# A change to a kernel

A Trainium2 kernel in raw Bass. Each change is traced through the code before it is run; then its result is given, and at the end why.

## The inputs

From the reference program:

~~~python
kernel_name = 'mk_seq_preln_d1_jaxref_r4_00af31'
~~~

The reference program's inputs, by name, type and shape:

~~~text
L0_attn_x: float32 [4, 2048, 256]
L0_attn_Wq: float32 [256, 256]
L0_attn_bq: float32 [256]
L0_attn_Wk: float32 [256, 256]
L0_attn_bk: float32 [256]
L0_attn_Wv: float32 [256, 256]
L0_attn_bv: float32 [256]
L0_attn_Wo: float32 [256, 256]
L0_attn_bo: float32 [256]
L0_ffn_W_r: float32 [256, 256]
L0_ffn_W_k: float32 [256, 256]
L0_ffn_W_v: float32 [256, 256]
L0_ffn_mu_r: float32 [256]
L0_ffn_mu_k: float32 [256]
~~~

## The kernel

This version passes the check below. Parts that the changes do not touch are left out, as marked.

~~~python
from contextlib import ExitStack
import concourse.bass as bass
from concourse import mybir
F32 = mybir.dt.float32
BF16 = mybir.dt.bfloat16
I32 = mybir.dt.int32
ALU = mybir.AluOpType
ACT = mybir.ActivationFunctionType
AX = mybir.AxisListType
P = 128
B, N, C, H = 4, 2048, 256, 16
D = C // H
KH = C // P
TB = 512
TT = TB // P
BLOCKS = B * N // TB
BPB = N // TB
G = 4
UNITS = B * H // G
QB = N // TB
ITS = UNITS * QB
CH = N // P
KB = N // TB
PARTS = 3
PAIRS = ((0, 0), (1, 0), (2, 0), (0, 1), (1, 1), (0, 2))
# ... lines 26 to 31 stand in the diff
DMA = 16
class Steps:
    CREDIT = 2
    def __init__(self, sem, names):
        self.sem, self.names = sem, names
    def start(self, eng):
        eng.sem_inc(self.sem, self.CREDIT * len(self.names))
    def done(self, ins):
        ins.then_inc(self.sem, 1)
    def done_alone(self, eng):
        eng.sem_inc(self.sem, 1)
    def value(self, block, name):
        return (block + self.CREDIT) * len(self.names) + self.names.index(name) + 1
    def wait(self, eng, block, name):
        eng.wait_ge(self.sem, self.value(block, name))
LN_STEPS = ([f"stats{t}" for t in range(TT)] + ["all stats"] + [f"meanvar{t}" for t in range(TT)] +
            ["eps", "shift", "seed"] + [f"newton{n}{s}" for n in range(3) for s in "abc"] +
            [f"norm{t}" for t in range(TT)])
def settle(eng, sem):
    eng.sem_inc(sem, 1)
def layernorm(dve, steps, blk, x, xn, stats, mv, w, ready=None):
    ve, half, y, t, z = (w[:, n, :] for n in range(5))
    for n in range(TT):
        if ready:
            steps.wait(dve, blk, ready[n])
        steps.done(dve.bn_stats(stats[:, n, :], x[:, n, :]))
    steps.wait(dve, blk, f"stats{TT - 1}")
# ... lines 59 to 61 left out
    steps.wait(dve, blk, f"meanvar{TT - 1}")
    steps.done(dve.tensor_scalar(ve, mv[:, :, 1], EPS, None, ALU.add))
    steps.wait(dve, blk, "eps")
    steps.done(dve.tensor_scalar(half.bitcast(I32), ve.bitcast(I32), 1, None, ALU.logical_shift_right))
    steps.wait(dve, blk, "shift")
    steps.done(dve.tensor_scalar(y.bitcast(I32), half.bitcast(I32), -1.0, RSQRT_SEED, ALU.mult, ALU.add))
    last = "seed"
    for n in range(3):
        steps.wait(dve, blk, last)
        steps.done(dve.tensor_tensor(t, y, y, ALU.mult))
        steps.wait(dve, blk, f"newton{n}a")
        steps.done(dve.scalar_tensor_tensor(out=z, in0=t, scalar=-0.5, in1=ve, op0=ALU.mult, op1=ALU.mult))
        steps.wait(dve, blk, f"newton{n}b")
        steps.done(dve.scalar_tensor_tensor(out=y, in0=z, scalar=1.5, in1=y, op0=ALU.add, op1=ALU.mult))
        last = f"newton{n}c"
    steps.wait(dve, blk, last)
    for n in range(TT):
        steps.done(dve.tensor_scalar(xn[:, n, :], x[:, n, :], mv[:, n, 0:1], y[:, n:n + 1],
                                     ALU.subtract, ALU.mult))
def make_identity(pool, ident, sem):
    pool.memset(ident[:, :], 0.0).then_inc(sem, 1)
# ... lines 83 to 89 stand in the diff
        def sem(name):
            return ctx.enter_context(nc.semaphore(name))
        ident = sb("p_ident", [P, P], F32)
        w_sb = {n: sb(f"p_w{n}", [P, KH, C], F32) for n in "qkv"}
        bias = {n: sb(f"p_b{n}", [P, KH], F32) for n in "qk"}
        x_sb = [sb(f"p_x{s}", [P, TT, C], F32) for s in range(2)]
        xn = [sb(f"p_xn{s}", [P, TT, C], F32) for s in range(2)]
        xnT = [sb(f"p_xnT{s}", [P, KH, TB], F32) for s in range(2)]
        full = [sb(f"p_full{s}", [P, 4, TB], F32) for s in range(2)]
        rest = [sb(f"p_rest{s}", [P, 4, TB], F32) for s in range(2)]
        parts = [sb(f"p_parts{s}", [P, 4, PARTS, TB], BF16) for s in range(2)]
        v_sb = [sb(f"p_v{s}", [P, TT, C], F32) for s in range(2)]
        stats = sb("p_stats", [P, TT, 6], F32)
        mv = sb("p_mv", [P, TT, 2], F32)
        work = sb("p_work", [P, 5, TT], F32)
        s_w = sem("p_s_w")
# ... lines 106 to 112 stand in the diff
        pt = Steps(sem("p_s_pt"), ["turned0", "turned1"])
# ... lines 114 to 127 stand in the diff
                for n in range(4):
                    sp.dma_start(v_d[seq * 4 + n, :, bass.ds(tb * TT, TT), :],
                                 v_sb[s][:, :, n * G * D:(n + 1) * G * D]).then_inc(s_wr[s], DMA)
                for j, (n, h) in enumerate(jobs):
                    spl.wait(sp, blk, f"part2_{n}{h}")
                    settle(sp, s_gate)
                    dst = (q_d[blk, h] if n == "q" else
                           k_d[seq, h, :, :, bass.ds(tb * TB, TB)])
# ... lines 136 to 142 stand in the diff
                sp.dma_start(bias[n][:, :], src).then_inc(s_w, DMA)
            with sp.Fori(0, BLOCKS // 2 - 1) as turn:
                for s in range(2):
# ... lines 146 to 157 stand in the diff
        @block.vector
        def _(dve):
            ln.start(dve)
            spl.start(dve)
            def norm(blk, s, turn):
                dve.wait_ge(s_x[s], DMA * (turn + 1))
                layernorm(dve, ln, blk, x_sb[s], xn[s], stats, mv, work)
            def pair(turn, last):
                for s in range(2):
# ... lines 167 to 169 left out
                    for j, (n, h) in enumerate(jobs):
                        av.wait(dve, blk, f"part0_{n}{h}")
# ... lines 172 to 183 left out
        def _(te):
            pe.start(te)
            pt.start(te)
            te.wait_ge(s_id, 2)
            def turned(blk, s):
                act.wait(te, blk - 1, "xnT1")
                for t in range(TT):
                    ln.wait(te, blk, f"norm{t}")
# ... lines 192 to 196 left out
            def pair(turn, last):
                for s in range(2):
                    blk = turn * 2 + s
                    act.wait(te, blk, "xnT1")
                    for j, (n, h) in enumerate(jobs):
                        av.wait(te, blk - 1, f"part0_{n}{h}")
# ... lines 203 to 208 left out
                    av.wait(te, blk - 1, "v1")
# ... lines 210 to 217 left out
            te.wait_ge(s_w, DMA * 5)
# ... lines 219 to 222 left out
        def _(ac):
            act.start(ac)
            av.start(ac)
            ac.wait_ge(s_w, DMA * 5)
            def keep_turned(blk, s):
                for h in range(KH):
                    pt.wait(ac, blk, f"turned{h}")
                    act.done(ac.copy(xnT[s][:, h, :], psum[:, h, :]))
# ... lines 231 to 237 stand in the diff
                                              bias=bias[n][:, h:h + 1]))
                        av.done(ac.activation(parts[s][:, j, 0, :], psum[:, 2 + j, :], ACT.Identity,
                                              bias=bias[n][:, h:h + 1]))
                    if not (last and s):
                        keep_turned(blk + 1, 1 - s)
                    for t in range(0, TT, 2):
                        pe.wait(ac, blk, f"v{t // 2}")
                        av.done(ac.copy(v_sb[s][:, t:t + 2, :].rearrange("p t c -> p (t c)"),
                                        psum[:, 6 + t // 2, :]))
            keep_turned(0, 0)
# ... lines 248 to 254 stand in the diff
    NRING, TURN_AT, TURN_KB = 3, CH - AHEAD + 2, 2
    SLOTS = CH * KB + 2
    FIRST = LEAD * KB + 2
    with ExitStack() as ctx:
        def sb(name, shape, dt):
# ... lines 260 to 271 stand in the diff
        m_rest = sb("a_mrest", [P, G * TT], F32)
        m_parts = sb("a_mparts", [P, PARTS, G * TT], BF16)
# ... lines 274 to 282 stand in the diff
        s_sp = sem("a_s_sp")
        s_mx = sem("a_s_mx")
        s_ch = sem("a_s_ch")
# ... lines 286 to 295 stand in the diff
            return it + 1 + late, (c + AHEAD) % CH
        TURN = TURN_AT * KB + TURN_KB
        def slot(it, n):
            return FIRST + SLOTS * it + n, RING + (FIRST + n) % NRING
        def tile(it, c, kb):
            n = c * KB + kb
            return slot(it, n + 2 * (n >= TURN))
        SKIPPED = TURN - (CH - AHEAD) * KB
        BEFORE = range(-AHEAD, CH)
# ... lines 305 to 336 stand in the diff
                    sp.dma_start(num_d[bass.ds(head * D, D), bass.ds(seq * N + qb * TB, TB)],
                                 o_sb[row:row + D, :]).then_inc(s_out, DMA)
                    sp.dma_start(den_d[seq, bass.ds(head, 1), bass.ds(qb * TB, TB)],
                                 o_sb[row + D:row + D + 1, :]).then_inc(s_out, DMA)
# ... lines 341 to 383 stand in the diff
            pool.wait_ge(s_one, 1)
            pool.memset(v_st[:, :, :, D:D + 1], 1.0).then_inc(s_one, 1)
            for u in range(2):
                pool.wait_ge(s_one, 2 + u)
                pool.memset(ks[SR:MR, u, :, :], 1.0).then_inc(s_one, 1)
            pool.wait_ge(s_one, 4)
            def copy_v(it, c):
                pool.tensor_copy(v_st[:, c, :, 0:D],
                                 v_in[:, (it // QB) % 2, c, :].rearrange("p (g d) -> p g d", g=G)
                                 ).then_inc(s_vc, 1)
            pool.wait_ge(s_v, V_INC * G)
            for c in range(CH):
                copy_v(0, c)
            with pool.Fori(0, ITS - 1) as it:
                for c in range(CH):
                    if c in (0, CH - CH // G):
# ... lines 400 to 409 stand in the diff
                    for half in range(2):
                        ac.wait_ge(s_st, it * 2 * CH + 2 * c + half + 1)
                        ac.activation(p_sb[:, c % 2, 2 * half:2 * half + 2, :],
                                      psum[:, ST + 2 * half:ST + 2 * half + 2, :], ACT.Exp,
                                      scale=SCALE).then_inc(s_exp, 1)
# ... lines 415 to 420 stand in the diff
                if k:
# ... lines 422 to 434 stand in the diff
                dve.wait_ge(s_mr, M_INC * (it + 1) + DMA)
                dve.tensor_copy(m_rows[:, :], psum[0:PARTS * G * TT, bank, 0:P // 2].bitcast(BF16)
                                ).then_inc(s_mx, 2)
            def body(it, steps):
                for c in steps:
                    for kb in range(KB):
# ... lines 441 to 443 left out
                        if (c, kb) == (CH - AHEAD, 0):
                            dve.wait_ge(s_ch, (it + 1) * CHAIN + 1)
                        dve.wait_ge(s_sp, n + 1)
                        dve.tensor_reduce(mx[:, stream(it, c)[1], kb:kb + 1], psum[:, bank, :], AX.X, ALU.max
                                          ).then_inc(s_mx, 1)
                        if c == CH - AHEAD:
# ... lines 450 to 455 stand in the diff
            body(ITS - 2, range(CH - AHEAD))
            for k in range(1, CHAIN):
                chain(ITS - 2, k)
# ... lines 459 to 464 stand in the diff
                te.wait_ge(s_exp, it * 2 * CH + 2 * c + half + 1)
                for g in range(2 * half, 2 * half + 2):
                    mm = te.matmul(psum[:, ST + g, :], ks[0:MR, (it // QB) % 2, g, c * P:(c + 1) * P],
                                   qs[0:MR, it % QRING, g * TB:(g + 1) * TB], start=True, stop=True)
# ... lines 469 to 479 left out
            def turn(it):
                n, bank = slot(it, TURN)
                te.wait_ge(s_ch, CHAIN * (it + 2))
                te.wait_ge(s_mx, n + 1)
                settle(te, s_te)
                te.transpose(psum[0:PARTS * G * TT, bank, 0:P // 2].bitcast(BF16),
                             m_parts[:, :, :].rearrange("p a n -> p (a n)"), ident[:, :]).then_inc(s_sp, 2)
# ... lines 487 to 495 left out
            def body(it, steps):
                te.wait_ge(s_mr, M_INC * (it + 1) + DMA)
                for c in range(CH):
                    pair = stream(it, c)[1]
                    ahead = c < steps
                    if ahead and c == 0:
                        te.wait_ge(s_k, K_INC * (it + G))
                    if ahead and pair == 3 * TT:
                        te.wait_ge(s_k, K_INC * (it + G + 1))
                    if ahead and pair == 0:
                        te.wait_ge(s_q, Q_INC * (it + 3))
# ... lines 507 to 514 left out
                    if ahead:
                        peak(it, c, (2, 3))
                    if c == TURN_AT and 0 < steps < CH:
                        te.wait_ge(s_mx, NRING + slot(it, TURN)[0] - SKIPPED)
# ... lines 519 to 524 stand in the diff
            te.wait_ge(s_q, Q_INC)
            for n in range(G):
                te.wait_ge(s_k, K_INC * (n + 1))
# ... lines 528 to 530 left out
            te.wait_ge(s_q, Q_INC * (QRING - 1))
            for c in range(CH - AHEAD, CH):
                peak(-1, c, range(KB))
            with te.Fori(0, ITS - 2) as it:
# ... lines 535 to 541 stand in the diff
        def sem(name):
            return ctx.enter_context(nc.semaphore(name))
# ... lines 544 to 554 stand in the diff
        xr, xk = two("xr", [P, KH, TB]), two("xk", [P, KH, TB])
# ... lines 556 to 586 stand in the diff
            with eng.Fori(0, B - 1) as seq:
                for n in range(BPB):
                    turn(seq * BPB + n, n)
            for n in range(BPB):
                turn((B - 1) * BPB + n, n)
        def there(blk):
            return not isinstance(blk, int) or blk < BLOCKS
        def uses(blk):
# ... lines 595 to 625 stand in the diff
                sp.dma_start(out_v[blk, :, :, :], y[n % 2][:, :, :]).then_inc(s_out[n % 2], DMA)
            for s in range(2):
# ... lines 628 to 685 stand in the diff
                    vb.wait(ac, blk - 1, "prev")
                    at.done(ac.copy(xT[n % 2][:, k, 1:TB + 1], psum[:, 2 + k, :]))
            def turn(blk, n):
                s = n % 2
                pb_.wait(ac, blk, "k")
                gb.wait(ac, blk - 1, "sq")
                ab.done(ac.activation(kr[:, :, :], psum[:, 4:6, :], ACT.Relu))
                pb_.wait(ac, blk, "r")
                vy.wait(ac, blk - 2, "gated")
                ab.done(ac.activation(gate[s][:, :, :].rearrange("p t c -> p (t c)"),
                                      psum[:, 6:8, :].rearrange("p a c -> p (a c)"), ACT.Sigmoid))
# ... lines 697 to 715 stand in the diff
                gb.wait(dve, blk - 2, "y")
                pf_t.wait(dve, blk - 1, "turned1")
                for b in range(2):
                    pf.wait(dve, blk, ("proj0", "proj")[b])
                    ln.done(dve.tensor_tensor(x1[s][:, 2 * b:2 * b + 2, :].rearrange("p t c -> p (t c)"),
                                              psum[:, b, :],
                                              x_sb[s][:, 2 * b:2 * b + 2, :].rearrange("p t c -> p (t c)"),
                                              ALU.add))
                layernorm(dve, ln, blk, x1[s], xn, stats, mv, work, ready=["x10", "x10", "x11", "x11"])
                at.wait(dve, blk, "xT1")
                if n % BPB == 0:
                    vb.done(dve.memset(xT[s][:, :, 0:1], 0.0))
                else:
                    vb.done(dve.tensor_copy(xT[s][:, :, 0:1], xT[1 - s][:, :, TB:TB + 1]))
                vb.wait(dve, blk, "prev")
                vb.done(dve.tensor_tensor(diff[:, :, :], xT[s][:, :, 1:TB + 1], xT[s][:, :, 0:TB],
                                          ALU.subtract))
                vb.wait(dve, blk, "diff")
                pb_.wait(dve, blk - 2, "r")
                for name, dst, mu in (("xk", xk, "mk"), ("xr", xr, "mr")):
                    for k in range(KH):
                        vb.done(dve.scalar_tensor_tensor(out=dst[s][:, k, :], in0=diff[:, k, :],
                                                         scalar=col[mu][:, k:k + 1], in1=xT[s][:, k, 0:TB],
                                                         op0=ALU.mult, op1=ALU.add))
            def back(blk, n):
                s = n % 2
                pb_.wait(dve, blk, "v")
                ab.wait(dve, blk, "gate")
                dve.wait_ge(s_out[s], DMA * (uses(blk) + 1))
                vy.done(dve.tensor_tensor(y[s][:, :, :].rearrange("p t c -> p (t c)"),
                                          psum[:, 4:6, :].rearrange("p a c -> p (a c)"),
                                          gate[s][:, :, :].rearrange("p t c -> p (t c)"), ALU.mult))
            def turn(blk, n):
                if there(blk + 1):
# ... lines 750 to 761 stand in the diff
                    for k in range(KH):
                        mm = te.matmul(psum[:, bank + t // 2, (t % 2) * C:(t % 2 + 1) * C],
                                       lhsT[:, k, t * P:(t + 1) * P], w[:, k, :],
                                       start=(k == 0), stop=(k == KH - 1))
                    if t == 1 and halves:
                        steps.done(mm)
                steps.done(mm)
            def proj(blk, n):
                af.wait(te, blk, "bias1")
                ln.wait(te, blk - 1, "x11")
                by_token(0, hT[n % 2], w_sb["o"], pf, halves=True)
            def turned(blk, n):
                at.wait(te, blk - 1, "xT1")
                for t in range(TT):
                    ln.wait(te, blk, f"norm{t}")
# ... lines 777 to 781 left out
            def products(blk, n):
                s = n % 2
                vb.wait(te, blk, "xk1")
                vy.wait(te, blk - 1, "gated")
# ... lines 786 to 790 left out
                vb.wait(te, blk, "xr1")
                ab.wait(te, blk - 1, "gate")
# ... lines 793 to 796 left out
            def turn(blk, n):
# ... lines 798 to 805 left out
            turns(te, turn)
def build(nc, a):
    dram = nc.dram_tensor
    q_d = dram("q_parts", (BLOCKS, KH, PARTS, P, TB), BF16).ap()
    k_d = dram("k_parts", (B, KH, PARTS, P, N), BF16).ap()
    v_d = dram("v_rows", (UNITS, P, CH, G * D), F32).ap()
# ... lines 812 to 822 stand in the diff
    import numpy as np
    from concourse.bass_utils import run_bass_kernel_spmd
    turned = {"wqT": L0_attn_Wq, "wkT": L0_attn_Wk, "wvT": L0_attn_Wv, "woT": L0_attn_Wo,
              "fwrT": L0_ffn_W_r, "fwkT": L0_ffn_W_k, "fwvT": L0_ffn_W_v}
    arrays = {n: np.ascontiguousarray(np.asarray(w).T) for n, w in turned.items()}
    columns = {"bq": L0_attn_bq, "bk": L0_attn_bk, "bv": L0_attn_bv, "mu_r": L0_ffn_mu_r, "mu_k": L0_ffn_mu_k}
    arrays.update({n: np.ascontiguousarray(np.asarray(w).reshape(KH, P).T) for n, w in columns.items()})
    arrays.update(x=np.asarray(L0_attn_x), bo=np.asarray(L0_attn_bo))
# ... lines 831 to 836 left out
~~~

## The check

Each version is built for the chip and then run in the instruction-level simulator with its race detector on. The run must end, and the outputs must be finite and agree with the reference within bounds. A version can fail by a data race, a semaphore race, a deadlock, NaN or inf, wrong values, a read of memory that it has not written, or a refusal by the build. The simulator fills memory that was never written with NaN and refuses most reads of bytes that still belong to an earlier tile. The race detector takes semaphore waits and drains, with what follows from them, as order. Queue order serves between TensorE's matmuls and transposes, except in the row-tile case below; on another engine it does not order a compute instruction's write after an earlier compute instruction's read, whatever the distance. It also counts as data races, when nothing orders them, two engines on one PSUM bank and 32-partition quadrant, reads included; two matmuls from different row tiles of one tiling mode into one bank and quadrant; and two Pool instructions in which different Q7 cores both read or both write the same 16 partitions, the cores being counted from each operand's start partition. A wait on an engine's compute instruction covers its earlier compute instructions. Most reads of SBUF or PSUM bytes last written under another tensor's name are refused, padding included.

## Change 1, to the kernel above

~~~diff
--- before.py
+++ after.py
@@ -26,6 +26,8 @@
 SR = len(PAIRS) * D
 MR = SR + PARTS
 QRING = 4
+OUTPUTS = 2 * G
+STORES = 4 + 4
 SCALE = float(D) ** 0.5
 EPS = 1e-5
 RSQRT_SEED = float(0x5F3759DF)
@@ -83,7 +85,121 @@
     pool.wait_ge(sem, 1)
     pool.affine_select(out=ident[:, :], in_=ident[:, :], compare_op=ALU.not_equal, fill=1.0, base=0,
                        pattern=[[-1, P]], channel_multiplier=1).then_inc(sem, 1)
-def stage_project(nc, psum, x, wqT, wkT, wvT, bq, bk, q_d, k_d, v_d):
+class AttendInputs:
+    K_INC, Q_INC, V_INC = DMA * len(PAIRS), DMA * len(PAIRS), DMA
+    def __init__(self, ctx, nc, q_d, k_d, v_d):
+        self.q_d, self.k_d, self.v_d = q_d, k_d, v_d
+        self.ks = ctx.enter_context(nc.sbuf_tensor("a_ks", [MR, 2, G, N], BF16))
+        self.qs = ctx.enter_context(nc.sbuf_tensor("a_qs", [MR, QRING, G * TB], BF16))
+        self.v_in = ctx.enter_context(nc.sbuf_tensor("a_vin", [P, 2, CH, G * D], F32))
+        self.s_k = ctx.enter_context(nc.semaphore("a_s_k"))
+        self.s_q = ctx.enter_context(nc.semaphore("a_s_q"))
+        self.s_v = ctx.enter_context(nc.semaphore("a_s_v"))
+        self.s_wr = [ctx.enter_context(nc.semaphore(f"p_s_wr{s}")) for s in range(2)]
+    def load_k(self, sp, piece):
+        dst = self.ks[:, (piece // G) % 2, piece % G, :]
+        for r, (_, a) in enumerate(PAIRS):
+            sp.dma_start(dst[r * D:(r + 1) * D, :],
+                         self.k_d[piece // H, (piece // (H // KH)) % KH, a,
+                                  bass.ds((piece % (H // KH)) * D, D), :]).then_inc(self.s_k, DMA)
+    def load_q(self, sp, it):
+        seq, grp, qb = it // (G * QB), (it // QB) % G, it % QB
+        src = self.q_d[seq * QB + qb, grp // 2, :, bass.ds((grp % 2) * G * D, G * D), :].rearrange(
+            "a (g d) t -> a d g t", d=D)
+        for r, (a, _) in enumerate(PAIRS):
+            sp.dma_start(self.qs[r * D:(r + 1) * D, it % QRING, :].rearrange("p (g t) -> p g t", g=G),
+                         src[a]).then_inc(self.s_q, DMA)
+    def load_v(self, sp, piece):
+        c = (piece % G) * (CH // G)
+        sp.dma_start(self.v_in[:, (piece // G) % 2, bass.ds(c, CH // G), :],
+                     self.v_d[piece // G, :, bass.ds(c, CH // G), :]).then_inc(self.s_v, DMA)
+    def first(self, sp, n):
+        sp.wait_ge(self.s_k, self.K_INC * n)
+        sp.wait_ge(self.s_q, self.Q_INC * min(n, QRING - 1))
+        sp.wait_ge(self.s_v, self.V_INC * n)
+        self.load_k(sp, n)
+        if n < QRING - 1:
+            self.load_q(sp, n)
+        self.load_v(sp, n)
+class MixInputs:
+    HH = H // KH
+    N_IN = (HH + 2) * KH
+    W = H * N // P
+    NW = 4 + 3 + 1
+    def __init__(self, ctx, nc, x, num_d, den_d, rden_d, bv, woT, bo, wrT, wkT, wvT, mu_r, mu_k):
+        def sb(name, shape):
+            return ctx.enter_context(nc.sbuf_tensor(name, shape, F32))
+        def sem(name):
+            return ctx.enter_context(nc.semaphore(name))
+        def two(name, shape):
+            return [sb(f"m_{name}{s}", shape) for s in range(2)]
+        self.x_v = x.rearrange("b (m t p) c -> (b m) p t c", p=P, t=TT)
+        self.num_d, self.den_d, self.rden_d = num_d, den_d, rden_d
+        self.weights = {"o": woT, "r": wrT, "k": wkT, "v": wvT}
+        self.columns = {"bv": bv, "mr": mu_r, "mk": mu_k}
+        self.bo = bo
+        self.w_sb = {n: sb(f"m_w{n}", [P, KH, C]) for n in "orkv"}
+        self.col = {n: sb(f"m_{n}", [P, KH]) for n in ("bv", "mr", "mk")}
+        self.bo_sb = sb("m_bo", [P, C])
+        self.x_sb = two("x", [P, TT, C])
+        self.num, self.rden, self.hT = (two(n, [P, KH, TB]) for n in ("num", "rden", "hT"))
+        self.den, self.inv = sb("m_den", [P, B, self.W]), sb("m_inv", [P, B, self.W])
+        self.o_sb = sb("a_o", [P, TB])
+        self.s_w, self.s_gate, self.s_inv = sem("m_s_w"), sem("m_s_gate"), sem("m_s_inv")
+        self.s_den, self.s_rden = ([sem(f"m_s_{n}{seq}") for seq in range(B)] for n in ("den", "rden"))
+        self.s_in = [sem(f"m_s_in{s}") for s in range(2)]
+        self.s_num = sem("a_s_out")
+        self.ln = Steps(sem("m_s_ln"), ["x10", "x11"] + LN_STEPS)
+        self.pf = Steps(sem("m_s_pf"), ["proj0", "proj"])
+        self.gf = Steps(sem("m_s_gf"), ["h0", "h1", "xb"])
+        self.af = Steps(sem("m_s_af"), ["bias0", "bias1"])
+    def by_seq(self, t, seq):
+        return t[seq].rearrange("h (a w) -> (h a) w", w=self.W)
+    def load_constants(self, sp):
+        for n, src in self.weights.items():
+            sp.dma_start(self.w_sb[n][:, :, :], src.rearrange("(k p) n -> p k n", p=P)).then_inc(self.s_w, DMA)
+        for n, src in self.columns.items():
+            sp.dma_start(self.col[n][:, :], src).then_inc(self.s_w, DMA)
+        sp.dma_start(self.bo_sb[:, :], self.bo.rearrange("(o c) -> o c", o=1).to_broadcast([P, C])
+                     ).then_inc(self.s_w, DMA)
+    def load_sums(self, sp, seq):
+        sp.dma_start(self.den[:, seq, :], self.by_seq(self.den_d, seq)).then_inc(self.s_den[seq], DMA)
+    def invert(self, dve, seq):
+        dve.wait_ge(self.s_den[seq], DMA)
+        dve.reciprocal(self.inv[:, seq, :], self.den[:, seq, :]).then_inc(self.s_inv, 1)
+    def store_inverse(self, sp, seq):
+        sp.wait_ge(self.s_inv, seq + 1)
+        sp.dma_start(self.by_seq(self.rden_d, seq), self.inv[:, seq, :]).then_inc(self.s_rden[seq], DMA)
+    def load(self, sp, blk, n):
+        s = n % 2
+        self.gf.wait(sp, blk - 2, "xb")
+        self.ln.wait(sp, blk - 2, "x11")
+        settle(sp, self.s_gate)
+        tok = bass.ds(blk * TB, TB)
+        for k in range(KH):
+            sp.dma_start(self.num[s][:, k, :], self.num_d[k * P:(k + 1) * P, tok]).then_inc(self.s_in[s], DMA)
+            for h in range(self.HH):
+                sp.dma_start(self.rden[s][h * D:(h + 1) * D, k, :],
+                             self.rden_d[blk // BPB, k * self.HH + h:k * self.HH + h + 1,
+                                         bass.ds((blk % BPB) * TB, TB)].to_broadcast([D, TB])
+                             ).then_inc(self.s_in[s], DMA)
+            sp.dma_start(self.x_sb[s][:, 2 * k:2 * k + 2, :], self.x_v[blk, :, 2 * k:2 * k + 2, :]
+                         ).then_inc(self.s_in[s], DMA)
+    def heads(self, pool, blk, n):
+        s = n % 2
+        pool.wait_ge(self.s_in[s], DMA * self.N_IN * (blk // 2 + 1))
+        for k in range(KH):
+            self.pf.wait(pool, blk - 2, "proj")
+            self.gf.done(pool.tensor_tensor(self.hT[s][:, k, :], self.num[s][:, k, :],
+                                            self.rden[s][:, k, :], ALU.mult))
+        self.gf.done(pool.tensor_tensor(self.x_sb[s][:, :, :], self.x_sb[s][:, :, :],
+                                        self.bo_sb[:, :].unsqueeze(1).to_broadcast([P, TT, C]), ALU.add))
+    def add_bias(self, ac, blk, n):
+        for k in range(KH):
+            self.gf.wait(ac, blk, f"h{k}")
+            self.af.done(ac.activation(self.hT[n % 2][:, k, :], self.hT[n % 2][:, k, :], ACT.Identity,
+                                       bias=self.col["bv"][:, k:k + 1]))
+def stage_project(nc, psum, x, wqT, wkT, wvT, bq, bk, q_d, k_d, v_d, ahead):
     with ExitStack() as ctx:
         def sb(name, shape, dt):
             return ctx.enter_context(nc.sbuf_tensor(name, shape, dt))
@@ -106,7 +222,7 @@
         s_id = sem("p_s_id")
         s_gate = sem("p_s_gate")
         s_x = [sem(f"p_s_x{s}") for s in range(2)]
-        s_wr = [sem(f"p_s_wr{s}") for s in range(2)]
+        s_wr = ahead.s_wr
         jobs = [("q", 0), ("q", 1), ("k", 0), ("k", 1)]
         ln = Steps(sem("p_s_ln"), LN_STEPS)
         pe = Steps(sem("p_s_pe"), [f"{n}{h}" for n, h in jobs] + ["v0", "v1"])
@@ -114,14 +230,13 @@
         act = Steps(sem("p_s_act"), ["xnT0", "xnT1"])
         av = Steps(sem("p_s_av"), [f"{s}{n}{h}" for n, h in jobs for s in ("full_", "part0_")] + ["v0", "v1"])
         spl = Steps(sem("p_s_spl"), [f"{s}{n}{h}" for n, h in jobs for s in ("rest_", "part1_", "part2_")])
-        PER_SLOT = 4 + 4
         x_v = x.rearrange("b (m t p) c -> (b m) p t c", p=P, t=TT)
         block = ctx.enter_context(nc.Block())
         @block.sync
         def _(sp):
-            def load(s, blk, turn):
+            def load(s, blk):
                 sp.dma_start(x_sb[s][:, :, :], x_v[blk, :, :, :]).then_inc(s_x[s], DMA)
-            def store(s, blk, turn):
+            def store(s, blk):
                 av.wait(sp, blk, "v1")
                 settle(sp, s_gate)
                 seq, tb = blk // BPB, blk % BPB
@@ -136,7 +251,7 @@
                     sp.dma_start(dst.rearrange("a p t -> p a t"), parts[s][:, j, :, :]).then_inc(s_wr[s], DMA)
             for s in range(2):
                 sp.sem_inc(s_wr[s], DMA)
-                load(s, s, 0)
+                load(s, s)
             for n, src in (("q", wqT), ("k", wkT), ("v", wvT)):
                 sp.dma_start(w_sb[n][:, :, :], src.rearrange("(k p) n -> p k n", p=P)).then_inc(s_w, DMA)
             for n, src in (("q", bq), ("k", bk)):
@@ -146,12 +261,14 @@
                     blk = turn * 2 + s
                     ln.wait(sp, blk, f"norm{TT - 1}")
                     settle(sp, s_gate)
-                    load(s, blk + 2, turn)
-                    store(s, blk, turn)
+                    load(s, blk + 2)
+                    store(s, blk)
             for s in range(2):
-                store(s, BLOCKS - 2 + s, BLOCKS // 2 - 1)
-            for s in range(2):
-                sp.wait_ge(s_wr[s], DMA * (PER_SLOT * (BLOCKS // 2) + 1))
+                blk = BLOCKS - 2 + s
+                av.wait(sp, blk - 1, "v1")
+                settle(sp, s_gate)
+                ahead.first(sp, s)
+                store(s, blk)
         @block.gpsimd
         def _(pool):
             make_identity(pool, ident, s_id)
@@ -231,7 +348,7 @@
             def pair(turn, last):
                 for s in range(2):
                     blk = turn * 2 + s
-                    ac.wait_ge(s_wr[s], DMA * (PER_SLOT * turn + 1))
+                    ac.wait_ge(s_wr[s], DMA * (STORES * turn + 1))
                     for j, (n, h) in enumerate(jobs):
                         pe.wait(ac, blk, f"{n}{h}")
                         av.done(ac.activation(full[s][:, j, :], psum[:, 2 + j, :], ACT.Identity,
@@ -248,7 +365,7 @@
             with ac.Fori(0, BLOCKS // 2 - 1) as turn:
                 pair(turn, False)
             pair(BLOCKS // 2 - 1, True)
-def stage_attend(nc, psum, q_d, k_d, v_d, num_d, den_d):
+def stage_attend(nc, psum, num_d, den_d, inputs, ahead):
     LEAD = CH + 5
     AHEAD = LEAD - CH
     ST, O, RING = 0, 4, 5
@@ -260,12 +377,10 @@
             return ctx.enter_context(nc.sbuf_tensor(name, shape, dt))
         def sem(name):
             return ctx.enter_context(nc.semaphore(name))
-        ks = sb("a_ks", [MR, 2, G, N], BF16)
-        qs = sb("a_qs", [MR, QRING, G * TB], BF16)
-        v_in = sb("a_vin", [P, 2, CH, G * D], F32)
+        ks, qs, v_in = inputs.ks, inputs.qs, inputs.v_in
         v_st = sb("a_vst", [P, CH, G, 32], F32)
         p_sb = sb("a_p", [P, 2, G, TB], F32)
-        o_sb = sb("a_o", [P, TB], F32)
+        o_sb = ahead.o_sb
         ident = sb("a_ident", [P, P], BF16)
         mx = sb("a_mx", [P, G * TT, KB], F32)
         m = sb("a_m", [P, G * TT], F32)
@@ -274,9 +389,7 @@
         m_rows = sb("a_mrows", [PARTS * G * TT, P], BF16)
         s_id = sem("a_s_id")
         s_one = sem("a_s_one")
-        s_k = sem("a_s_k")
-        s_q = sem("a_s_q")
-        s_v = sem("a_s_v")
+        s_k, s_q, s_v = inputs.s_k, inputs.s_q, inputs.s_v
         s_vc = sem("a_s_vc")
         s_st = sem("a_s_st")
         s_exp = sem("a_s_exp")
@@ -286,10 +399,10 @@
         s_mr = sem("a_s_mr")
         s_pv = sem("a_s_pv")
         s_oe = sem("a_s_oe")
-        s_out = sem("a_s_out")
-        s_te, s_sp_gate = sem("a_s_te"), sem("a_s_gate")
-        K_INC, Q_INC, V_INC = DMA * len(PAIRS), DMA * len(PAIRS), DMA
-        M_INC, OUT_INC = DMA * PARTS, DMA * 2 * G
+        s_out = ahead.s_num
+        s_te, s_gate = sem("a_s_te"), sem("a_s_gate")
+        K_INC, Q_INC, V_INC = inputs.K_INC, inputs.Q_INC, inputs.V_INC
+        M_INC, OUT_INC = DMA * PARTS, DMA * OUTPUTS
         CHAIN = 5
         def stream(it, c):
             late = c >= CH - AHEAD
@@ -305,32 +418,15 @@
         block = ctx.enter_context(nc.Block())
         @block.sync
         def _(sp):
-            def load_k(piece):
-                dst = ks[:, (piece // G) % 2, piece % G, :]
-                for r, (_, a) in enumerate(PAIRS):
-                    sp.dma_start(dst[r * D:(r + 1) * D, :],
-                                 k_d[piece // H, (piece // (H // KH)) % KH, a,
-                                     bass.ds((piece % (H // KH)) * D, D), :]).then_inc(s_k, DMA)
-            def load_q(it):
-                seq, grp, qb = it // (G * QB), (it // QB) % G, it % QB
-                src = q_d[seq * QB + qb, grp // 2, :, bass.ds((grp % 2) * G * D, G * D), :].rearrange(
-                    "a (g d) t -> a d g t", d=D)
-                for r, (a, _) in enumerate(PAIRS):
-                    sp.dma_start(qs[r * D:(r + 1) * D, it % QRING, :].rearrange("p (g t) -> p g t", g=G),
-                                 src[a]).then_inc(s_q, DMA)
-            def load_v(piece):
-                c = (piece % G) * (CH // G)
-                sp.dma_start(v_in[:, (piece // G) % 2, bass.ds(c, CH // G), :],
-                             v_d[piece // G, :, bass.ds(c, CH // G), :]).then_inc(s_v, DMA)
             def rows(it):
                 sp.wait_ge(s_mx, NRING + slot(it - 1, TURN)[0] + 2)
-                settle(sp, s_sp_gate)
+                settle(sp, s_gate)
                 for a in range(PARTS):
                     sp.dma_start(qs[SR + a:SR + a + 1, it % QRING, :].rearrange("o (n p) -> o n p", p=P),
                                  m_rows[a * G * TT:(a + 1) * G * TT, :]).then_inc(s_mr, DMA)
             def out(it):
                 sp.wait_ge(s_oe, it + 2)
-                settle(sp, s_sp_gate)
+                settle(sp, s_gate)
                 seq, grp, qb = it // (G * QB), (it // QB) % G, it % QB
                 for g in range(G):
                     head, row = grp * G + g, 32 * g
@@ -341,43 +437,50 @@
             def body(it, k, q):
                 sp.wait_ge(s_st, it * 2 * CH + 1)
                 sp.wait_ge(s_vc, it * CH + CH)
-                settle(sp, s_sp_gate)
+                settle(sp, s_gate)
                 if k:
-                    load_k(it + G)
-                    load_v(it + G)
+                    inputs.load_k(sp, it + G)
+                    inputs.load_v(sp, it + G)
                 else:
                     sp.sem_inc(s_k, K_INC)
                     sp.sem_inc(s_v, V_INC)
                 if q:
-                    load_q(it + QRING - 1)
+                    inputs.load_q(sp, it + QRING - 1)
                 else:
                     sp.sem_inc(s_q, Q_INC)
                 if not isinstance(it, int) or it + 1 < ITS:
                     rows(it + 1)
                 sp.wait_ge(s_k, K_INC * (it + G + 1))
-                settle(sp, s_sp_gate)
+                settle(sp, s_gate)
                 sp.wait_ge(s_v, V_INC * (it + G + 1))
-                settle(sp, s_sp_gate)
+                settle(sp, s_gate)
                 sp.wait_ge(s_q, Q_INC * (it + QRING))
-                settle(sp, s_sp_gate)
+                settle(sp, s_gate)
                 out(it)
             sp.sem_inc(s_out, DMA)
             sp.sem_inc(s_mr, DMA)
-            for n in range(G):
-                load_k(n)
-                if n < QRING - 1:
-                    load_q(n)
-                load_v(n)
-                sp.wait_ge(s_k, K_INC * (n + 1))
-                sp.wait_ge(s_q, Q_INC * min(n + 1, QRING - 1))
+            for n in range(2, G):
+                inputs.first(sp, n)
+            for s in range(2):
+                sp.wait_ge(inputs.s_wr[s], DMA * (STORES * (BLOCKS // 2) + 1))
             rows(0)
             with sp.Fori(0, ITS - G) as it:
                 body(it, True, True)
             for it in range(ITS - G, ITS):
+                if it == ITS - 2:
+                    ahead.load_constants(sp)
+                    for seq in range(B - 1):
+                        ahead.load_sums(sp, seq)
+                if it == ITS - 1:
+                    for seq in range(B - 1):
+                        ahead.store_inverse(sp, seq)
+                    for n in range(2):
+                        sp.wait_ge(ahead.s_rden[0], DMA)
+                        ahead.load(sp, n, n)
                 body(it, False, it + QRING - 1 < ITS)
-            sp.wait_ge(s_out, DMA + OUT_INC * ITS)
         @block.gpsimd
         def _(pool):
+            ahead.gf.start(pool)
             make_identity(pool, ident, s_id)
             pool.wait_ge(s_id, 2)
             pool.memset(v_st[:, :, :, :], 0.0).then_inc(s_one, 1)
@@ -400,10 +503,14 @@
                         pool.wait_ge(s_v, V_INC * (it + G + (c > 0)))
                     pool.wait_ge(s_pv, it * CH + c + 3)
                     copy_v(it + 1, c)
+            pool.wait_ge(ahead.s_w, DMA * ahead.NW)
+            for n in range(2):
+                ahead.heads(pool, n, n)
         @block.scalar
         def _(ac):
             ac.sem_inc(s_exp, 2)
             ac.sem_inc(s_oe, 1)
+            ahead.af.start(ac)
             with ac.Fori(0, ITS) as it:
                 for c in range(CH):
                     ac.wait_ge(s_pv, it * CH + c + 1)
@@ -415,6 +522,9 @@
                 ac.wait_ge(s_pv, it * CH + CH + 2)
                 ac.wait_ge(s_out, it * OUT_INC + DMA)
                 ac.copy(o_sb[:, :], psum[:, O, :]).then_inc(s_oe, 1)
+            ac.wait_ge(ahead.s_w, DMA * ahead.NW)
+            for n in range(2):
+                ahead.add_bias(ac, n, n)
         @block.vector
         def _(dve):
             def chain(it, k):
@@ -422,13 +532,18 @@
                     dve.wait_ge(s_ch, (it + 1) * CHAIN + k)
                 else:
                     dve.wait_ge(s_mx, NRING + tile(it, CH - AHEAD - 1, KB - 1)[0] + 1)
-                [lambda: dve.tensor_reduce(m[:, :], mx[:, :, :], AX.X, ALU.max),
-                 lambda: dve.tensor_scalar(m_parts[:, 0, :], m[:, :], -1.0, None, ALU.mult),
-                 lambda: dve.scalar_tensor_tensor(out=m_rest[:, :], in0=m[:, :], scalar=-1.0,
-                                                  in1=m_parts[:, 0, :], op0=ALU.mult, op1=ALU.subtract),
-                 lambda: dve.tensor_copy(m_parts[:, 1, :], m_rest[:, :]),
-                 lambda: dve.tensor_tensor(m_parts[:, 2, :], m_rest[:, :], m_parts[:, 1, :], ALU.subtract),
-                 ][k]().then_inc(s_ch, 1)
+                if k == 0:
+                    ins = dve.tensor_reduce(m[:, :], mx[:, :, :], AX.X, ALU.max)
+                elif k == 1:
+                    ins = dve.tensor_scalar(m_parts[:, 0, :], m[:, :], -1.0, None, ALU.mult)
+                elif k == 2:
+                    ins = dve.scalar_tensor_tensor(out=m_rest[:, :], in0=m[:, :], scalar=-1.0,
+                                                   in1=m_parts[:, 0, :], op0=ALU.mult, op1=ALU.subtract)
+                elif k == 3:
+                    ins = dve.tensor_copy(m_parts[:, 1, :], m_rest[:, :])
+                else:
+                    ins = dve.tensor_tensor(m_parts[:, 2, :], m_rest[:, :], m_parts[:, 1, :], ALU.subtract)
+                ins.then_inc(s_ch, 1)
             def keep_rows(it):
                 n, bank = slot(it, TURN)
                 dve.wait_ge(s_sp, n + 2)
@@ -450,6 +565,7 @@
                             chain(it, kb + 1)
                     if c == CH - AHEAD - 1:
                         chain(it, 0)
+            ahead.ln.start(dve)
             body(-1, BEFORE)
             with dve.Fori(0, ITS - 2) as it:
                 body(it, range(CH))
@@ -459,6 +575,8 @@
             dve.wait_ge(s_sp, slot(ITS - 2, TURN)[0])
             dve.sem_inc(s_mx, SKIPPED)
             keep_rows(ITS - 2)
+            for seq in range(B - 1):
+                ahead.invert(dve, seq)
         @block.tensor
         def _(te):
             def scores(it, c, half):
@@ -519,6 +637,7 @@
                         te.sem_inc(s_sp, SKIPPED)
                         turn(it)
                 times_v(it, CH - 1)
+            ahead.pf.start(te)
             te.sem_inc(s_pv, 2)
             te.sem_inc(s_mx, NRING)
             te.wait_ge(s_id, 2)
@@ -535,7 +654,7 @@
                 body(it, CH)
             body(ITS - 2, CH - AHEAD)
             body(ITS - 1, 0)
-def stage_mix(nc, psum, x, num_d, den_d, rden_d, bv, woT, bo, wrT, wkT, wvT, mu_r, mu_k, out):
+def stage_mix(nc, psum, inputs, out):
     with ExitStack() as ctx:
         def sb(name, shape, dt):
             return ctx.enter_context(nc.sbuf_tensor(name, shape, dt))
@@ -544,11 +663,8 @@
         def two(name, shape):
             return [sb(f"m_{name}{s}", shape, F32) for s in range(2)]
         ident = sb("m_ident", [P, P], F32)
-        w_sb = {n: sb(f"m_w{n}", [P, KH, C], F32) for n in "orkv"}
-        col = {n: sb(f"m_{n}", [P, KH], F32) for n in ("bv", "mr", "mk")}
-        bo_sb = sb("m_bo", [P, C], F32)
-        x_sb, x1 = two("x", [P, TT, C]), two("x1", [P, TT, C])
-        num, rden, hT = two("num", [P, KH, TB]), two("rden", [P, KH, TB]), two("hT", [P, KH, TB])
+        w_sb, col, x_sb, hT = inputs.w_sb, inputs.col, inputs.x_sb, inputs.hT
+        x1 = two("x1", [P, TT, C])
         xn = sb("m_xn", [P, TT, C], F32)
         xT = two("xT", [P, KH, TB + 1])
         diff = sb("m_diff", [P, KH, TB], F32)
@@ -556,31 +672,19 @@
         kr, ka = sb("m_kr", [P, KH, TB], F32), sb("m_ka", [P, KH, TB], F32)
         gate = two("gate", [P, TT, C])
         y = two("y", [P, TT, C])
-        W = H * N // P
-        den, inv = sb("m_den", [P, B, W], F32), sb("m_inv", [P, B, W], F32)
         stats = sb("m_stats", [P, TT, 6], F32)
         mv = sb("m_mv", [P, TT, 2], F32)
         work = sb("m_work", [P, 5, TT], F32)
-        s_w, s_id, s_gate = sem("m_s_w"), sem("m_s_id"), sem("m_s_gate")
-        s_inv = sem("m_s_inv")
-        s_den, s_rden = ([sem(f"m_s_{n}{seq}") for seq in range(B)] for n in ("den", "rden"))
-        s_in = [sem(f"m_s_in{s}") for s in range(2)]
+        s_id, s_gate = sem("m_s_id"), inputs.s_gate
         s_out = [sem(f"m_s_out{s}") for s in range(2)]
-        HH = H // KH
-        N_IN = (HH + 2) * KH
-        ln = Steps(sem("m_s_ln"), ["x10", "x11"] + LN_STEPS)
-        pf = Steps(sem("m_s_pf"), ["proj0", "proj"])
+        ln, pf, gf, af = inputs.ln, inputs.pf, inputs.gf, inputs.af
         pf_t = Steps(sem("m_s_pt"), ["turned0", "turned1"])
         pb_ = Steps(sem("m_s_pb"), ["k", "r", "v"])
-        gf = Steps(sem("m_s_gf"), ["h0", "h1", "xb"])
         gb = Steps(sem("m_s_gb"), ["sq", "y"])
-        af = Steps(sem("m_s_af"), ["bias0", "bias1"])
         at = Steps(sem("m_s_at"), ["xT0", "xT1"])
         ab = Steps(sem("m_s_ab"), ["relu", "gate"])
         vb = Steps(sem("m_s_vb"), ["prev", "diff", "xk0", "xk1", "xr0", "xr1"])
         vy = Steps(sem("m_s_vy"), ["gated"])
-        NW = 4 + 3 + 1
-        x_v = x.rearrange("b (m t p) c -> (b m) p t c", p=P, t=TT)
         out_v = out.rearrange("b (m t p) c -> (b m) p t c", p=P, t=TT)
         block = ctx.enter_context(nc.Block())
         def turns(eng, turn):
@@ -595,31 +699,6 @@
             return blk // 2
         @block.sync
         def _(sp):
-            def by_seq(t, seq):
-                return t[seq].rearrange("h (a w) -> (h a) w", w=W)
-            for seq in range(B):
-                sp.dma_start(den[:, seq, :], by_seq(den_d, seq)).then_inc(s_den[seq], DMA)
-            for n, src in (("o", woT), ("r", wrT), ("k", wkT), ("v", wvT)):
-                sp.dma_start(w_sb[n][:, :, :], src.rearrange("(k p) n -> p k n", p=P)).then_inc(s_w, DMA)
-            for n, src in (("bv", bv), ("mr", mu_r), ("mk", mu_k)):
-                sp.dma_start(col[n][:, :], src).then_inc(s_w, DMA)
-            sp.dma_start(bo_sb[:, :], bo.rearrange("(o c) -> o c", o=1).to_broadcast([P, C])
-                         ).then_inc(s_w, DMA)
-            def front(blk, n):
-                s = n % 2
-                gf.wait(sp, blk - 2, "xb")
-                ln.wait(sp, blk - 2, "x11")
-                settle(sp, s_gate)
-                tok = bass.ds(blk * TB, TB)
-                for k in range(KH):
-                    sp.dma_start(num[s][:, k, :], num_d[k * P:(k + 1) * P, tok]).then_inc(s_in[s], DMA)
-                    for h in range(HH):
-                        sp.dma_start(rden[s][h * D:(h + 1) * D, k, :],
-                                     rden_d[blk // BPB, k * HH + h:k * HH + h + 1,
-                                            bass.ds((blk % BPB) * TB, TB)].to_broadcast([D, TB])
-                                     ).then_inc(s_in[s], DMA)
-                    sp.dma_start(x_sb[s][:, 2 * k:2 * k + 2, :], x_v[blk, :, 2 * k:2 * k + 2, :]
-                                 ).then_inc(s_in[s], DMA)
             def back(blk, n):
                 gb.wait(sp, blk, "y")
                 settle(sp, s_gate)
@@ -628,58 +707,36 @@
                 sp.sem_inc(s_out[s], DMA)
             def turn(blk, n):
                 if there(blk + 3):
-                    front(blk + 3, n + 3)
+                    inputs.load(sp, blk + 3, n + 3)
                 back(blk, n)
-            for seq in range(B):
-                sp.wait_ge(s_inv, seq + 1)
-                sp.dma_start(by_seq(rden_d, seq), inv[:, seq, :]).then_inc(s_rden[seq], DMA)
-                if seq == 0:
-                    sp.wait_ge(s_rden[0], DMA)
-                    front(0, 0)
-                if seq == 1:
-                    front(1, 1)
-            for seq in range(1, B):
-                sp.wait_ge(s_rden[seq], DMA)
-            front(2, 2)
+            sp.wait_ge(inputs.s_num, DMA * (OUTPUTS * ITS + 1))
+            inputs.load_sums(sp, B - 1)
+            for seq in range(1, B - 1):
+                sp.wait_ge(inputs.s_rden[seq], DMA)
+            inputs.load(sp, 2, 2)
+            inputs.store_inverse(sp, B - 1)
+            sp.wait_ge(inputs.s_rden[B - 1], DMA)
             turns(sp, turn)
             for s in range(2):
                 sp.wait_ge(s_out[s], DMA * (BLOCKS // 2 + 1))
         @block.gpsimd
         def _(pool):
-            gf.start(pool)
             gb.start(pool)
             make_identity(pool, ident, s_id)
-            pool.wait_ge(s_w, DMA * NW)
-            def front(blk, n):
-                s = n % 2
-                pool.wait_ge(s_in[s], DMA * N_IN * (uses(blk) + 1))
-                for k in range(KH):
-                    pf.wait(pool, blk - 2, "proj")
-                    gf.done(pool.tensor_tensor(hT[s][:, k, :], num[s][:, k, :], rden[s][:, k, :], ALU.mult))
-                gf.done(pool.tensor_tensor(x_sb[s][:, :, :], x_sb[s][:, :, :],
-                                           bo_sb[:, :].unsqueeze(1).to_broadcast([P, TT, C]), ALU.add))
             def turn(blk, n):
                 s = n % 2
                 ab.wait(pool, blk, "relu")
                 pb_.wait(pool, blk - 1, "v")
                 gb.done(pool.tensor_tensor(ka[:, :, :], kr[:, :, :], kr[:, :, :], ALU.mult))
                 if there(blk + 2):
-                    front(blk + 2, n + 2)
+                    inputs.heads(pool, blk + 2, n + 2)
                 vy.wait(pool, blk, "gated")
                 gb.done(pool.tensor_tensor(y[s][:, :, :], y[s][:, :, :], x1[s][:, :, :], ALU.add))
-            for n in range(2):
-                front(n, n)
             turns(pool, turn)
         @block.scalar
         def _(ac):
-            for steps in (af, at, ab):
+            for steps in (at, ab):
                 steps.start(ac)
-            ac.wait_ge(s_w, DMA * NW)
-            def add_bias(blk, n):
-                for k in range(KH):
-                    gf.wait(ac, blk, f"h{k}")
-                    af.done(ac.activation(hT[n % 2][:, k, :], hT[n % 2][:, k, :], ACT.Identity,
-                                          bias=col["bv"][:, k:k + 1]))
             def keep_turned(blk, n):
                 for k in range(KH):
                     pf_t.wait(ac, blk, f"turned{k}")
@@ -697,19 +754,13 @@
                 if there(blk + 1):
                     keep_turned(blk + 1, n + 1)
                 if there(blk + 2):
-                    add_bias(blk + 2, n + 2)
-            add_bias(0, 0)
+                    inputs.add_bias(ac, blk + 2, n + 2)
             keep_turned(0, 0)
-            add_bias(1, 1)
             turns(ac, turn)
         @block.vector
         def _(dve):
-            for steps in (ln, vb, vy):
+            for steps in (vb, vy):
                 steps.start(dve)
-            for seq in range(B):
-                dve.wait_ge(s_den[seq], DMA)
-                dve.reciprocal(inv[:, seq, :], den[:, seq, :]).then_inc(s_inv, 1)
-            dve.wait_ge(s_w, DMA * NW)
             def front(blk, n):
                 s = n % 2
                 gf.wait(dve, blk, "xb")
@@ -750,12 +801,12 @@
                     front(blk + 1, n + 1)
                 back(blk, n)
             front(0, 0)
+            inputs.invert(dve, B - 1)
             turns(dve, turn)
         @block.tensor
         def _(te):
-            for steps in (pf, pf_t, pb_):
+            for steps in (pf_t, pb_):
                 steps.start(te)
-            te.wait_ge(s_w, DMA * NW)
             te.wait_ge(s_id, 2)
             def by_token(bank, lhsT, w, steps, halves=False):
                 for t in range(TT):
@@ -812,11 +863,15 @@
     num_d = dram("numerators", (C, B * N), F32).ap()
     den_d = dram("denominators", (B, H, N), F32).ap()
     rden_d = dram("inverse_denominators", (B, H, N), F32).ap()
-    with nc.psum_tensor("psum", [P, 8, TB], F32) as psum:
-        stage_project(nc, psum, a["x"], a["wqT"], a["wkT"], a["wvT"], a["bq"], a["bk"], q_d, k_d, v_d)
-        stage_attend(nc, psum, q_d, k_d, v_d, num_d, den_d)
-        stage_mix(nc, psum, a["x"], num_d, den_d, rden_d, a["bv"], a["woT"], a["bo"], a["fwrT"], a["fwkT"],
-                  a["fwvT"], a["mu_r"], a["mu_k"], a["out"])
+    with ExitStack() as ctx:
+        psum = ctx.enter_context(nc.psum_tensor("psum", [P, 8, TB], F32))
+        attend_inputs = AttendInputs(ctx, nc, q_d, k_d, v_d)
+        mix_inputs = MixInputs(ctx, nc, a["x"], num_d, den_d, rden_d, a["bv"], a["woT"], a["bo"], a["fwrT"],
+                               a["fwkT"], a["fwvT"], a["mu_r"], a["mu_k"])
+        stage_project(nc, psum, a["x"], a["wqT"], a["wkT"], a["wvT"], a["bq"], a["bk"], q_d, k_d, v_d,
+                      attend_inputs)
+        stage_attend(nc, psum, num_d, den_d, attend_inputs, mix_inputs)
+        stage_mix(nc, psum, mix_inputs, a["out"])
 def kernel(L0_attn_x, L0_attn_Wq, L0_attn_bq, L0_attn_Wk, L0_attn_bk, L0_attn_Wv, L0_attn_bv,
            L0_attn_Wo, L0_attn_bo, L0_ffn_W_r, L0_ffn_W_k, L0_ffn_W_v, L0_ffn_mu_r, L0_ffn_mu_k):
     import concourse.bacc as bacc
~~~

### Trace

1. Hunks in order.
   - Constants: `OUTPUTS = 8`, `STORES = 8`.
   - `AttendInputs`: holds ks, qs, v_in, s_k, s_q, s_v, s_wr; adds `first`.
   - `MixInputs`: holds weights, columns, x_sb, num, rden, hT, den, inv, o_sb, several semaphores, and Steps ln, pf, gf, af.
   - Project: SP calls `ahead.first(sp, s)` before each of the two last stores; the final s_wr waits go.
   - Attend: loaders replaced, s_wr waits moved in, final s_out wait gone; constants, sums, inverses and loads 0 and 1 added at its 62 and 63; Pool `heads`, ACT `add_bias` and DVE `invert` tails added; the `chain` lambdas become branches.
   - Mix: prologue reduced, s_w waits removed, `invert(dve, 3)` after `front(0, 0)`.
   - Build: both input objects are allocated before the stages.

2. Space, bytes per partition. AttendInputs: 32768 + 16384 + 8192 = 57344. MixInputs: 8192 + 24 + 1024 + 8192 + 24576 + 8192 + 2048 = 52248. Project: ident 512, w 6144, bias 16, x, xn and xnT 24576, full and rest 32768, parts 24576, v 8192, stats, mv and work 208, giving 96992. The sum is 206584, against about 212992 (224 less 16 KiB by the Trainium skill's SBUF page). It fits with about 6,200 to spare. Attend adds about 25.5 KB and mix about 66 KB, both smaller than project.

3. Does `first(sp, 0)` in project read k_d, q_d and v_d before their stores land? Piece 0 reads `k_d[0, 0]` over all N, q_d block 0 and v_d unit 0, so blocks 0 to 3. SP has waited `av.wait(sp, 13, "v1")`. ACT at turn 6 first waited `s_wr[s] >= DMA * (8*6 + 1)` for both slots, so the stores of blocks 0 to 11 landed. Closed through ACT. For s=1 it waits on av of block 14, later still.

4. Pieces 2 and 3 in attend precede the s_wr waits. `2 // H` and `3 // H` are 0, v unit 0, q block 2: all from sequence 0, closed by step 3. Later pieces follow `wait_ge(inputs.s_wr[s], DMA * 65)`. Total increments per slot are 1 + 8*8 = 65, so the wait is met, and only once all have landed.

5. Can different loads satisfy one s_k wait? `first(n)` waits s_k >= 96n before issuing load n, so loads are serial. After `first(3)` no direct wait for 384 exists. `body(0)` waits s_st >= 1. TensorE passed `s_k, K_INC * (n + 1)` for n up to 3 and `Q_INC * (QRING - 1)` before any body, and s_vc >= 16 needs Pool's `s_v, V_INC * G`. So load 4 starts after 0 to 3 are complete. `min(n, 3)` gives q waits 0, 1, 2, 3 and loads q 0, 1, 2: serial too. `first(0)` waits for zero and passes at once.

6. Project's last store DMAs may still read parts and v_sb when attend writes its own tensors. With stack allocation attend's tensors span offsets 0 to about 25568. In project, parts begin at 6672 + 24576 + 32768 = 64016, and v_sb lies above. What attend covers is ident, w, bias, x, xn and part of xnT, none of them a store source. Mix's y reaches about 66064 and touches parts, but SP waited for s_wr in attend. Closed by that layout and wait.

7. ks rows: DMAs write 0..95, Pool memset writes `ks[SR:MR]` = 96..98. Disjoint, so early loading is no conflict.

8. Are denominators complete at it=62? `load_sums` for 0 to 2 needs out(0..47). SP has passed out(61), which waits s_oe >= 63, so ACT finished iteration 61 after `s_out >= 61*OUT_INC + DMA`. Outs 0 to 60 landed. Ordered.

9. Deadlock at it=63: `store_inverse` waits s_inv, which DVE raises after `keep_rows(62)`. That needs s_mr for rows(62), issued in body(61), and s_sp from TensorE. SP's body(62) already waited on keep_rows(62) through rows(63). s_den was issued at 62. TensorE body(63) needs rows(63), and ACT's iteration 63 needs out(62), both issued in body(62). Pool needs s_v up to 67*V_INC, which body(62) supplies. Nobody waits on a later SP action, so no cycle.

10. `ahead.load` 0 and 1: `gf.value(-2, "xb")` = 3 and `gf.value(-1, "xb")` = 6, against credit 6 from Pool; ln needs 2 and L + 2 out of 2L. Starts stand at the head of the Pool and DVE blocks. num_d tokens 0..1023 are sequence 0; rden of sequence 0 is waited by `s_rden[0]`. Increments per load: 2*(1+8+1) = 20 = N_IN.

11. Pool tail: s_w total is 4+3+1 = 8 DMAs = `NW`. Heads wait s_in, and pf credit came from TensorE. The operands are SBUF on 128 partitions, legal for Pool. ACT waits s_w, then h0/h1. DVE's reciprocal waits s_den and writes separate slices.

12. Removed s_w waits in mix. TensorE first reads w["o"] after `af.wait(te, blk, "bias1")`, where ACT had waited s_w. DVE reads col[mu] in front after `gf.wait(dve, blk, "xb")`, where Pool had waited s_w. Both are covered by transitivity.

13. Removed s_out wait: out(63) reads a_o, which is now persistent and not reused. Inverse stores 0 to 2 read persistent inv. rows(63) was awaited by TensorE. Mix waits `s_num >= DMA * (8*64 + 1)`, the exact total, before `load_sums(3)`.

14. Mix prologue cycle? SP waits in `load(2)` for ln x11 of block 0. DVE runs `front(0, 0)` before `invert(3)`, and that front needs TensorE's proj(0) and ACT's `keep_turned(0, 0)`, not SP. Then invert(3) finds s_den[3] issued, SP stores, waits, and enters turns. s_inv reaches 4. No cycle in the printed lines. The body of TensorE's turn is left out.

15. s_in reuse: load(2) follows `gf.wait(sp, 0, "xb")`, so Pool has passed its slot 0 wait for 20 DMAs. Blocks 4 to 11 use rden 1 and 2, waited before load(2); 12 and up follow `s_rden[3]`. `blk // 2 + 1` equals the old `uses(blk) + 1`. The chain branches keep the same five instructions in the same order.

16. Nothing found fails. The riskiest access is the project-stage read of k_d, closed by `av.wait(sp, blk - 1, "v1")` with ACT's s_wr wait; next is the in-flight store across the stage boundary, closed by layout. The forecast is that it passes.

Verdict before the run: it passes the check (chance of passing: 84 in 100).

### Result

The version passed the check.

## Why change 1 passed

A near version failed with a data race:

~~~text
RaceCondition: Single-core race (core 0)
WRITE(m_diff) without proper synchronization with prior op READ(a_o) that updates a_s_out to 8096, but this WRITE only waited on a_s_out >= 8080. The prior op is SDMA packets on HWDGE queue of SP (qSPDynamicHW) engines 0,1,2,3,4,5,6,7,8,9,10,11,12,13,14,15 (#1731 on engine 0).
Prior Instruction I-1698 :  SP DMACopy out=[dt.float32@numerators_set+1580544:[[8192, 16], [1, 512]]] in=[dt.float32@a_o_set:[[512, 16], [1, 512]]] queue=qSPDynamicHW mode=Copy oob_is_err=True cce_op=AluOpType.bypass single_packet=False ant_dge_precooked=True  update:S[a_s_out]+=16
[cut]
~~~

From that version to this one:

~~~diff
--- before.py
+++ after.py
@@ -145,4 +145,5 @@
         self.num, self.rden, self.hT = (two(n, [P, KH, TB]) for n in ("num", "rden", "hT"))
         self.den, self.inv = sb("m_den", [P, B, self.W]), sb("m_inv", [P, B, self.W])
+        self.o_sb = sb("a_o", [P, TB])
         self.s_w, self.s_gate, self.s_inv = sem("m_s_w"), sem("m_s_gate"), sem("m_s_inv")
         self.s_den, self.s_rden = ([sem(f"m_s_{n}{seq}") for seq in range(B)] for n in ("den", "rden"))
@@ -380,5 +381,5 @@
         v_st = sb("a_vst", [P, CH, G, 32], F32)
         p_sb = sb("a_p", [P, 2, G, TB], F32)
-        o_sb = sb("a_o", [P, TB], F32)
+        o_sb = ahead.o_sb
         ident = sb("a_ident", [P, P], BF16)
         mx = sb("a_mx", [P, G * TT, KB], F32)
~~~

The place most easily broken is the output buffer of the last iteration. The change drops `sp.wait_ge(s_out, DMA + OUT_INC * ITS)`, so the eight stores of `out(63)` may still read `a_o` when the mix block starts. The full count is now awaited only by the mix block's SP, with `sp.wait_ge(inputs.s_num, DMA * (OUTPUTS * ITS + 1))`, 8208. DVE does not wait for it before its first writes.

What holds is the placement: `self.o_sb = sb("a_o", [P, TB])` sits in `MixInputs`, entered on the outer `ExitStack`, and `o_sb = ahead.o_sb` uses it. Its bytes are not handed to the mix tensors.

The near version allocated `a_o` inside attend. By tensor sizes, and assuming stack order, it began 24576 bytes into that stage's space, and `m_diff` covers 21008 to 25104. The message names that pair: a write of `m_diff` knew only `a_s_out` >= 8080 (16 + 128*63), while the first store of `out(63)` raises it to 8096.

The deciding rule is the DMA page's, shared by the message: only the full completion count shows that a DMA is finished. Before the change, the removed wait protected these bytes.

On a chip. No chip run of this version is shown, and a pass in the simulator leaves that open.

The trace in hindsight. Step 13 decided it: "a_o, which is now persistent and not reused". Step 16 ranks the early `k_d` read as riskiest, while the near run failed on the bytes closed in step 13. Recounted and holding: 206584 bytes in step 2, 65 increments in step 4, 25568, 64016 and 66064 in step 6, 67 in step 9, 20 in step 10, and 8*64 + 1 = 513 increments in step 13. No step's conclusion is false, but step 9's "Nobody waits on a later SP action" is too wide: Pool's tail waits `s_in`, which SP raises only after `store_inverse`; there is still no cycle, since nothing SP waits for in attend needs that tail. Step 6 assumes stack layout; step 14 rests partly on TensorE's left-out turn body. The pass settles, for the simulator, the early loads of steps 3 and 4, the space, and the missing cycle.

To carry over. When a stage's final wait on output DMAs moves into the next stage, check that the buffer those DMAs read keeps its bytes until the moved wait, or that every engine writing over them is ordered after it.
